# A change to a kernel

A Trainium2 kernel in raw Bass. Each change is traced through the code before it is run; then its result is given, and at the end why.

## The inputs

From the reference program:

~~~python
kernel_name = 'mk_gnn_preln_d2_gnn_r8_b52c8a'
~~~

The reference program's inputs, by name, type and shape:

~~~text
x: float32 [6250, 128]
src: int32 [106250]
dst: int32 [106250]
edge_attr_128: float32 [106250, 128]
edge_weight: float32 [106250]
L0_gnn_W_msg: float32 [384, 128]
L0_gnn_W_self: float32 [128, 128]
L1_gnn_W1_l: float32 [128, 128]
L1_gnn_b1_l: float32 [128]
L1_gnn_W1_r: float32 [128, 128]
L1_gnn_W2_l: float32 [128, 128]
L1_gnn_b2_l: float32 [128]
L1_gnn_W2_r: float32 [128, 128]
~~~

## The kernel

This version passes the check below. Parts that the changes do not touch are left out, as marked.

~~~python
from contextlib import ExitStack
import concourse.bass as bass
from concourse import mybir
P = 128
NODES, EDGES, FEATS = 6250, 106250, 128
BLOCKS = -(-NODES // P)
USED = BLOCKS * P
TILES = 13
CHUNK = P * TILES
CHUNKS = -(-EDGES // CHUNK)
LINE = CHUNKS * TILES
ACC = (BLOCKS + 1) * P
PAD_NODE = ACC - 1
EPS = 1e-5
UNROLL = 7
STEPS = BLOCKS // UNROLL
PARTS = ((0, 4), (4, 3))
KEYS = BLOCKS
GROUP = 5
GCOLS = GROUP * KEYS
GROUPS = 20
NCHUNK = GROUPS * GROUP
BANKS = GROUPS // 2
BCOLS = 2 * GCOLS
HALF = GROUPS // 2
HNODES = HALF * GROUP
COUNTED = 63
HALVES = 2 * COUNTED
SUPER = 7
SNODES = SUPER * HNODES
SUPERS = 18
SEGMENTS = ((0, 2), (2, 4), (4, 6), (6, 7))
MIX_AT = {3: 0, 6: 1, 8: 2, 11: 3, 13: 4, 16: 5}
TURN_AT = {4: 0, 7: 1, 9: 2, 12: 3, 14: 4}
POINTS = CHUNKS * GROUPS // P
RECORD = 4
TILE = P * RECORD
USES = [range(t * P // GROUPS, min(COUNTED, ((t + 1) * P - 1) // GROUPS + 1)) for t in range(POINTS)]
TILE_AT = {0: 0, **{(-(-(t * P - GROUPS + 1) // GROUPS) - 2) // 2 * 2: t for t in range(1, POINTS)}}
assert all(c > USES[t - 2][-1] for c, t in TILE_AT.items() if t >= 2) and all(c < USES[t][0] or t == 0 for c, t in TILE_AT.items())
EDGE_WORDS = TILES * FEATS + 2 * TILES
BATCHES = (((0, 4), (4, 7), (7, 10)), ((0, 3), (3, 7), (7, 10)))
NODES_AT = (2, 0)
LATE = STEPS - 2
SCALE_1 = 2048.0
assert STEPS * UNROLL == BLOCKS and CHUNKS % 2 == 0 and CHUNKS * NCHUNK >= NODES
assert BCOLS <= 512 and SUPERS * SUPER <= HALVES and SUPERS * SNODES >= USED and SCALE_1 * P ** 0.5 < 65504
assert SUPERS % 2 == 0 and COUNTED == CHUNKS - 1 and COUNTED * NCHUNK >= USED
LINES = COUNTED * NCHUNK // (2 * GROUP * GROUP)
W_I, W_J, W_E, W_SELF, W1_L, W1_R, W2_L, W2_R = range(8)
def gnn_program(nc, x, src, dst, dst_lines, factor_lines, edges, weights, biases, out):
    f32, i32, f16 = mybir.dt.float32, mybir.dt.int32, mybir.dt.float16
    ALU = mybir.AluOpType
    ACT = mybir.ActivationFunctionType
    AX = mybir.AxisListType
    PADDED = CHUNKS * CHUNK
    x_v = x.rearrange("(t p) f -> p t f", p=P)
    src_v = src[0:PADDED].rearrange("(c p j) -> c p j", p=P, j=TILES)
    dst_v = dst[0:PADDED].rearrange("(c p j) -> c p j", p=P, j=TILES)
    edge_v = edges.rearrange("(c p) w -> c p w", p=P)
    def scratch(name, shape, dt=f32):
        return nc.dram_tensor(name, shape, dt, kind="Internal").ap()
    table = [scratch(f"h_table{n}", (USED, FEATS)) for n in range(3)]
    table_v = [t.rearrange("(t p) f -> p t f", p=P) for t in table]
    record = scratch("record", (PADDED + P, RECORD))
    node_rows = scratch("node_rows", (2, COUNTED * NCHUNK))
    inv_row = scratch("inv_row", (COUNTED * NCHUNK,))
    counts = scratch("counts", (HALVES, P, KEYS * HNODES), f16)
    ctx = ExitStack()
    ctx.enter_context(nc.allow_non_contiguous_dma(reason="a few thousand integers, once"))
    with ctx:
        def sb(name, shape, dt=f32):
            return ctx.enter_context(nc.sbuf_tensor(name, shape, dt))
        def ps(name, width=512):
            return ctx.enter_context(nc.psum_tensor(name, [P, width], f32))
        def sem(name):
            return ctx.enter_context(nc.semaphore(name))
        x_sb = sb("x_sb", [P, BLOCKS, FEATS])
        h_all = sb("h_all", [P, BLOCKS * FEATS])
        h_sb = h_all[:, :].rearrange("p (t f) -> p t f", f=FEATS)
        halves = h_all[:, :].bitcast(f16).rearrange("p (t h f) -> p t h f", t=BLOCKS, h=2)
        hT = sb("hT", [P, USED])
        ACCS, ROWS = 3 * ACC, TILES * FEATS
        GATHERED = ACCS + 3 * ROWS + 2 * EDGE_WORDS
        STAGED = KEYS * HNODES // 2
        RING = SUPER * KEYS * HNODES // 2
        POINTERS = CHUNKS * GROUPS
        REGION = max(GATHERED + 2 * STAGED, GATHERED + 2 * POINTERS + 1)
        region = sb("region", [P, REGION])
        sums_all = region[:, 0:ACCS].rearrange("p (n c) -> p n c", n=3)
        accA, accE, accN = (region[:, n * ACC:(n + 1) * ACC] for n in range(3))
        z_sb = accA[:, 0:USED].rearrange("p (t f) -> p t f", f=FEATS)
        rows = [region[:, ACCS + b * ROWS:ACCS + (b + 1) * ROWS].rearrange("p (j f) -> p j f", j=TILES) for b in range(2)]
        factor_line = region[:, ACCS + ROWS:ACCS + ROWS + LINE]
        edges_at = ACCS + 2 * ROWS
        edge_sb = [region[:, edges_at + b * EDGE_WORDS:edges_at + (b + 1) * EDGE_WORDS] for b in range(2)]
        attr = [e[:, 0:ROWS].rearrange("p (j f) -> p j f", j=TILES) for e in edge_sb]
        dst_i = [e[:, ROWS:ROWS + TILES].bitcast(i32) for e in edge_sb]
        factor = [e[:, ROWS + TILES:EDGE_WORDS] for e in edge_sb]
        hots_home = region[:, GATHERED - ROWS:GATHERED]
        onehot = hots_home.rearrange("p (j f) -> p j f", j=TILES)
        staged = [region[:, GATHERED + h * STAGED:GATHERED + (h + 1) * STAGED].bitcast(f16)
                  .rearrange("p (a d) -> p a d", a=KEYS) for h in range(2)]
        def carve(home, taken, width, dt=f32, partitions=P):
            taken[0] += width
            assert taken[0] <= home.shape[1]
            part = home[0:partitions, taken[0] - width:taken[0]]
            return part if dt is f32 else part.bitcast(dt)
        late_low, late_high = [0], [0]
        low_home, high_home = region[:, ACC:ACCS], region[:, ACCS:REGION]
        ring = [carve(high_home, late_high, RING, f16), carve(low_home, late_low, RING, f16)]
        inv_deg = [carve(low_home, late_low, SNODES) for _ in range(2)]
        deg_lines = carve(high_home, late_high, COUNTED * NCHUNK // LINES, f32, LINES)
        rest_sb = carve(high_home, late_high, UNROLL * FEATS).rearrange("p (t f) -> p t f", f=FEATS)
        in_hT, in_accN, in_hots, in_staged = [0], [0], [0], [0]
        src_line, prev_line, work_a, work_b = (carve(hT, in_hT, LINE, i32) for _ in range(4))
        dst_line = carve(hT, in_hT, LINE + 1, i32)
        part_i = [carve(hT, in_hT, LINE, i32) for _ in range(2)]
        line_now = dst_line[:, 1:LINE + 1]
        record_sb = carve(accN, in_accN, RECORD * LINE).rearrange("p (q r) -> p q r", r=RECORD)
        junk = [carve(accN, in_accN, LINE) for _ in range(2)]
        iota_i = carve(accN, in_accN, GCOLS + 1, i32)
        iota_step_i = carve(accN, in_accN, P, i32)
        point_first_i = carve(accN, in_accN, POINTS, i32)
        part_i32 = carve(accN, in_accN, 1, i32)
        point_first, line_lo, in_line, line_no, node_f, node_neg = (carve(accN, in_accN, POINTS) for _ in range(6))
        base_f, top_f = carve(accN, in_accN, CHUNKS, f32, 1), carve(accN, in_accN, CHUNKS, f32, 1)
        span_i = carve(accN, in_accN, CHUNKS, i32, 1)
        below_f = carve(accN, in_accN, POINTS)
        dst_parts = [carve(hots_home, in_hots, LINE // 2 + 1).bitcast(f16) for _ in range(2)]
        row_pick = carve(hots_home, in_hots, POINTS * P // 2).bitcast(f16).rearrange("p (t v) -> p t v", v=P)
        iota_step = carve(hots_home, in_hots, P // 2).bitcast(f16)
        staged_home = region[:, GATHERED:REGION]
        group_size = carve(staged_home, in_staged, POINTERS, f32, 1)
        below_row = carve(staged_home, in_staged, POINTERS + 1, f32, 1)
        GW = GCOLS + 1 + P
        GHOTS, OWN = 2 * GROUPS, 2
        in_h = [0]
        ghot_all = carve(h_all, in_h, GROUPS * GW // 2, f16)
        tile_raw = carve(h_all, in_h, TILE)
        tile_words = tile_raw.rearrange("p (e r) -> p e r", r=RECORD)
        tiles = [carve(h_all, in_h, TILE).rearrange("p (r k) -> p r k", r=RECORD) for t in range(2)]
        own_hot = carve(h_all, in_h, NCHUNK // 2, f16)
        own_weight = carve(h_all, in_h, NCHUNK)
        node_sb = [carve(h_all, in_h, 2 * NCHUNK, f32, 1) for b in range(2)]
        sums_sb = carve(h_all, in_h, 2 * P)
        def ghot(k):
            at = k * GW
            return ghot_all[:, at:at + GCOLS], ghot_all[:, at + GCOLS + 1:at + GW]
        src_i = [sb(f"src_i{b}", [P, TILES], i32) for b in range(2)]
        dst_rel = [sb(f"dst_rel{b}", [P, TILES]) for b in range(2)]
        first_edge = sb("first_edge", [P, POINTS], i32)
        first_key = sb("first_key", [P, POINTS])
        w_sb = sb("w_sb", [P, 8, FEATS])
        bias_sb = sb("bias_sb", [P, 2, FEATS])
        iota_h = sb("iota_h", [P, GCOLS + 1], f16)
        ident = sb("ident", [P, P])
        ones = sb("ones", [P, P])
        ones_h = sb("ones_h", [P, 2], f16)
        eps_col = sb("eps_col", [P, 1])
        part_col = sb("part_col", [P, 1])
        pad_rec = sb("pad_rec", [P, RECORD])
        line_first = sb("line_first", [P, 1])
        tests = sb("tests", [1, 3])
        fast_row = sb("fast_row", [1, 1], i32)
        unsorted = sb("unsorted", [P, 1])
        line_min, line_max = sb("line_min", [P, 1]), sb("line_max", [P, 1])
        win_row = sb("win_row", [1, CHUNKS + 1, 2], i32)
        base_bc = sb("base_bc", [P, CHUNKS])
        stats = sb("stats", [P, 2 * UNROLL, 6])
        meanvar = sb("meanvar", [P, BLOCKS, 2])
        top_parts = sb("top_parts", [P, len(SEGMENTS)])
        std = sb("std", [P, BLOCKS])
        rstd = sb("rstd", [P, BLOCKS])
        shift = sb("shift", [P, BLOCKS])
        top_col = sb("top_col", [P, 1])
        top_one = sb("top_one", [1, 1])
        top_bits = sb("top_bits", [P, 1], i32)
        scale_bits = sb("scale_bits", [P, 1], i32)
        unscale = sb("unscale", [P, 1])
        mark = sb("mark", [1, 2])
        table_mark = sb("table_mark", [1, len(SEGMENTS)])
        pool_turn = sb("pool_turn", [P, 1])
        psAE, psNS = ps("psAE", 1024), ps("psNS", 1024)
        psA, psE, psN = psAE[:, 0:512], psAE[:, 512:1024], psNS[:, 0:512]
        psS = psNS[:, 512:1024]
        psW = [ps(f"psW{n}", 1024) for n in range(2)]
        psB = [psW[n // 2][:, n % 2 * 512:n % 2 * 512 + 512] for n in range(4)]
        psC = (psB, [psE, psN, psS])
        turn_bank = [psN[:, :], psS[:, :]]
        ps_nodes = psB[3][0:1, 0:2 * NCHUNK]
        ps_tile = psB[3]
        SUMS_AT = 2 * P
        ps_rest = psB[2:4]
        scaled = scale_bits[:, :].bitcast(f32)
        psL = [psW[0], psW[1], psAE, psNS]
        def below_bank(t):
            return psNS[0:1, t * P:(t + 1) * P] if t < 8 else psAE[0:1, (t - 8) * P:(t - 7) * P]
        const_in = sem("const_in")
        x_in = [sem(f"x_in{s}") for s in range(STEPS)]
        line_in = sem("line_in")
        factor_in = sem("factor_in")
        consts = sem("consts")
        v_self = sem("v_self")
        parts_i = sem("parts_i")
        parts_f = sem("parts_f")
        pads_made = sem("pads_made")
        record_made = sem("record_made")
        lines_f, picks_base = sem("lines_f"), sem("picks_base")
        unsorted_ready = sem("unsorted_ready")
        slow_self = sem("slow_self")
        record_out = sem("record_out")
        span_v, span_t = sem("span_v"), sem("span_t")
        windows = sem("windows")
        picks = sem("picks")
        lined = sem("lined")
        line_read = [sem("line_read_v"), sem("line_read_a")]
        below_v, below_t, below_ready = sem("below_v"), sem("below_t"), sem("below_ready")
        test_t = sem("test_t")
        own_made, own_read = sem("own_made"), sem("own_read")
        fast_ready = sem("fast_ready")
        RUNS = ("main", "general")
        acc_zero = [sem(f"acc_zero_{r}") for r in RUNS]
        src_in = [[sem(f"src_in_{r}{b}") for b in range(2)] for r in RUNS]
        meta_in = [[sem(f"meta_in_{r}{b}") for b in range(2)] for r in RUNS]
        rows_in = [[sem(f"rows_in_{r}{b}") for b in range(2)] for r in RUNS]
        hot_ready = [sem(f"hot_ready_{r}") for r in RUNS]
        win_done = [sem(f"win_done_{r}") for r in RUNS]
        rows_used = [sem(f"rows_used_{r}") for r in RUNS]
        rel_ready = [sem(f"rel_ready_{r}") for r in RUNS]
        added = [sem(f"added_{r}") for r in RUNS]
        turns = [sem(f"turns_{r}") for r in RUNS]
        stats_ready = [sem(f"stats_ready{p}") for p in range(2)]
        var_ready = [sem(f"var_ready{p}") for p in range(2)]
# ... lines 235 to 248 left out
        node_in = sem("node_in")
        deg_in, inv_made, inv_out = sem("deg_in"), sem("inv_made"), sem("inv_out")
        staged_n = sem("staged_n")
        counts_out = [sem(f"counts_out{h}") for h in range(2)]
        PASSES = (1, 2)
# ... lines 254 to 272 left out
        def row(t3, t):
            return t3[:, bass.ds(t, 1), :].rearrange("p a f -> p (a f)")
        def tile_parts(c):
            out, k = [], 0
            while k < GROUPS:
                t, at = divmod(c * GROUPS + k, P)
                n = min(GROUPS - k, P - at)
                out.append((t, at, k, n))
                k += n
            return out
        def pairs(engine, step):
            step(0, True, False)
            with engine.Fori(1, CHUNKS // 2 - 1) as i:
                step(i, False, False)
            step(CHUNKS // 2 - 1, False, True)
        @block.sync
        def _(sp):
# ... lines 290 to 296 left out
            def load_sources(g, b, c):
                sp.dma_start(src_i[b][:, :], src_v[bass.ds(c, 1), :, :].rearrange("a p j -> p (a j)")).then_inc(src_in[g][b], 16)
            def load_edges(g, b, c):
                sp.dma_start(edge_sb[b][:, :], edge_v[bass.ds(c, 1), :, :].rearrange("a p n -> p (a n)")).then_inc(meta_in[g][b], 16)
            def load_targets(g, b, c):
                sp.dma_start(dst_i[b], dst_v[bass.ds(c, 1), :, :].rearrange("a p j -> p (a j)")).then_inc(meta_in[g][b], 16)
# ... lines 303 to 315 left out
            for c in range(CHUNKS):
                b = c % 2
                if c + 2 < CHUNKS:
# ... lines 319 to 321 left out
                    load_edges(0, b, c + 2)
                if c < COUNTED:
                    for h in range(2):
                        sp.wait_ge(staged_n, c * BANKS + (h + 1) * (BANKS // 2))
                        sp.dma_start(counts[c * 2 + h, :, :], staged[h].rearrange("p a d -> p (a d)")).then_inc(counts_out[h], 16)
                    sp.wait_ge(node_kept, c + 1)
                    sp.dma_start(node_rows[:, c * NCHUNK:(c + 1) * NCHUNK].rearrange("(a r) n -> a r n", a=1),
                                 node_sb[b].rearrange("a (r n) -> a r n", r=2)).then_inc(node_out[b], 16)
            for b in range(2):
# ... lines 331 to 333 left out
            with sp.If(fast):
                sp.dma_start(accN[:, 0:COUNTED * NCHUNK], node_rows[0:1, :].to_broadcast([P, COUNTED * NCHUNK])).then_inc(node_in, 16)
                for h in range(2):
                    sp.wait_ge(counts_out[h], 16 * COUNTED)
                sp.dma_start(deg_lines, node_rows[1, :].rearrange("(p n) -> p n", p=LINES)).then_inc(deg_in, 16)
                def load_counts(p, k):
                    sp.dma_start(ring[k % 2].rearrange("p (c n) -> p c n", c=SUPER),
                                 counts[k * SUPER:(k + 1) * SUPER, :, :].rearrange("c p n -> p c n")).then_inc(ring_in[p][k % 2], 16)
                def load_inverse(p, k):
                    sp.dma_start(inv_deg[k % 2], inv_row[k * SNODES:(k + 1) * SNODES].rearrange("(a n) -> a n", a=1)
                                 .to_broadcast([P, SNODES])).then_inc(inv_in[p][k % 2], 16)
                sp.wait_ge(added[0], CHUNKS + 1)
                load_counts(1, 0)
                sp.wait_ge(inv_made, 2)
                sp.dma_start(inv_row.rearrange("(p n) -> p n", p=LINES), deg_lines).then_inc(inv_out, 16)
                sp.wait_ge(inv_out, 16)
                for p in PASSES:
# ... lines 351 to 355 left out
                    else:
                        sp.wait_ge(super_done[1], SUPERS - 1)
                        load_counts(2, 0)
                        sp.wait_ge(super_read[1], SUPERS + 1)
                        load_inverse(2, 0)
                        sp.wait_ge(super_done[1], SUPERS)
                        load_counts(2, 1)
                        sp.wait_ge(super_read[1], SUPERS + 2)
                        load_inverse(2, 1)
                    for k in range(2, SUPERS):
                        sp.wait_ge(super_done[p], k - 1)
                        load_counts(p, k)
                        sp.wait_ge(super_read[p], k + 1)
                        load_inverse(p, k)
            with sp.Else():
                for h in range(2):
                    sp.wait_ge(counts_out[h], 16 * COUNTED)
                for p in range(3):
                    if p == 0:
# ... lines 375 to 378 left out
                    def load_meta(b, c):
                        (load_edges if p == 0 else load_targets)(1, b, c)
# ... lines 381 to 423 left out
            def rows_of(g, b, from_table):
                for j in range(TILES):
                    pool.indirect_dma_start(
                        out=rows[b][:, j, :], out_offset=None, in_=from_table[:, :],
                        in_offset=bass.IndirectOffsetOnAxis(ap=src_i[b][:, j:j + 1], axis=0),
                    ).then_inc(rows_in[g][b], 16)
            def gather_tile(t):
                if t == 0:
                    pool.wait_ge(firsts_ready, 1)
                    pool.wait_ge(record_out, 32)
                    pool.wait_ge(h_turned[0], BLOCKS)
                else:
                    pool.wait_ge(tile_turned, t)
                pool.indirect_dma_start(
                    out=tile_raw, out_offset=None, in_=record[:, :],
                    in_offset=bass.IndirectOffsetOnAxis(ap=first_edge[:, t:t + 1], axis=0),
                ).then_inc(tile_in, 16)
# ... lines 441 to 461 left out
                def step(i, first):
                    for b in range(2):
                        pool.wait_ge(turns[1], i * 2 + (p * (CHUNKS + 1) + b + 1))
                        pool.wait_ge(src_in[1][b], i * 16 + (p * CHUNKS // 2 + 1) * 16)
                        if not first:
                            pool.wait_ge(rows_used[1], i * 2 + (p * CHUNKS + b - 1))
                        pool.tensor_tensor(pool_turn[:, :], eps_col[:, :], eps_col[:, :], ALU.add).then_inc(turns[1], 1)
                        rows_of(1, b, from_table)
# ... lines 470 to 493 left out
        def _(act):
            act.wait_ge(consts, 12)
            def deviations(p, i):
                act.wait_ge(var_ready[p], i * UNROLL + UNROLL)
                at = bass.ds(i * UNROLL, UNROLL)
                nc.scalar.activation(std[:, at], meanvar[:, at, 1], ACT.Sqrt, bias=eps_col[:, 0:1]).then_inc(std_ready[p], 1)
            def normal_rows(p, i, to):
                act.wait_ge(norm_ready[p], i + 1)
                for k in range(UNROLL):
                    t = i * UNROLL + k
                    nc.scalar.activation(row(to, t), row(x_sb, t), ACT.Relu, bias=shift[:, bass.ds(t, 1)],
                                         scale=rstd[:, bass.ds(t, 1)]).then_inc(h_ready[p], 1)
            def high_half(p, i):
                at = bass.ds(i * UNROLL, UNROLL)
                act.wait_ge(h_ready[p], i * UNROLL + UNROLL)
                nc.scalar.activation(halves[:, at, 0, :], z_sb[:, at, :], ACT.Copy,
                                     scale=SCALE_1 if p == 1 else scaled[:, 0:1]).then_inc(halves_hi[p], 1)
# ... lines 511 to 531 left out
            def keep_sums(c):
                act.wait_ge(win_done[0], c + 1)
                if c:
                    act.wait_ge(sums_turned, c)
                nc.scalar.activation(sums_sb, psA[:, 0:2 * P], ACT.Copy).then_inc(sums_kept, 1)
            def keep_tile(t):
                act.wait_ge(tile_turned, t + 1)
                if t >= 2:
                    act.wait_ge(ghot_ready, (USES[t - 2][-1] + 1) * GHOTS)
                    act.wait_ge(own_ready, (USES[t - 2][-1] + 1) * OWN)
                nc.scalar.activation(tiles[t % 2].rearrange("p r k -> p (r k)"), ps_tile, ACT.Copy).then_inc(tile_kept, 1)
            def keep_counts(c, m, lo, hi):
                act.wait_ge(counted, c * 3 + (m + 1))
                for k in range(lo, hi):
                    h, at = k // (BANKS // 2), k % (BANKS // 2) * 2 * GROUP
                    if k % (BANKS // 2) == 0 and c:
                        act.wait_ge(counts_out[h], c * 16)
                    nc.scalar.activation(staged[h][:, :, at:at + 2 * GROUP], psC[(c + m) % 2][k - lo][:, 0:BCOLS].rearrange("p (d a) -> p a d", a=KEYS),
                                         ACT.Copy).then_inc(staged_n, 1)
            def keep_nodes(c, m):
                act.wait_ge(counted, c * 3 + (m + 1))
                if c >= 2:
                    act.wait_ge(node_out[c % 2], c // 2 * 16)
                nc.scalar.activation(node_sb[c % 2], ps_nodes, ACT.Copy).then_inc(node_kept, 1)
            for c in range(CHUNKS):
                keep_sums(c)
                if c == COUNTED:
                    break
                if c == 0:
# ... lines 561 to 597 left out
        def _(pe):
# ... lines 599 to 602 left out
            def turn(p, lo, hi):
                for s in range(lo, hi):
                    for q, (at, width) in enumerate(PARTS):
                        first = s * UNROLL + at
                        pe.wait_ge(h_ready[p], first + width)
                        if s:
                            pe.wait_ge(hT_ready[p], first + width - UNROLL)
                        for n in range(width):
                            last = nc.tensor.transpose(turn_bank[q][:, n * P:(n + 1) * P], (h_sb if p == 0 else z_sb)[:, first + n, :], ident[:, :])
                        last.then_inc(h_turned[p], width)
            TERMS = {0: ((accA, W_J), (accE, W_E), (accN, W_I)),
                     1: ((hT, W1_R), (accA, W1_L)), 2: ((hT, W2_R), (accA, W2_L))}
            def products(s, q, terms, bank):
                at, width = PARTS[q]
                for n in range(width):
                    columns = slice((s * UNROLL + at + n) * P, (s * UNROLL + at + n + 1) * P)
                    for k, (frm, w) in enumerate(terms):
                        last = nc.tensor.matmul(bank[:, n * FEATS:(n + 1) * FEATS], frm[:, columns], w_sb[:, w, :],
                                                start=(k == 0), stop=(k == len(terms) - 1))
                return last
            def mix(p, s):
                for q, (at, width) in enumerate(PARTS):
                    if s:
                        pe.wait_ge(mix_read[p], (s - 1) * UNROLL + at + width)
                    products(s, q, TERMS[p], psB[q]).then_inc(mixed[p], width)
# ... lines 628 to 650 left out
            for s in range(STEPS):
                for q, (at, width) in enumerate(PARTS):
                    if s >= 2:
                        pe.wait_ge(own_read, (s - 2) * UNROLL + at + width)
                    for n in range(width):
                        t = s * UNROLL + at + n
                        last = nc.tensor.matmul(psB[s % 2 * 2 + q][:, n * FEATS:(n + 1) * FEATS], hT[:, t * P:(t + 1) * P], w_sb[:, W_SELF, :],
                                                start=True, stop=True)
                    last.then_inc(own_made, width)
            pe.wait_ge(own_read, BLOCKS)
            pe.wait_ge(fast_ready, 1)
            def sum_kind(n, lhs):
                for j in range(TILES):
                    last = nc.tensor.matmul(psA[:, n * P:(n + 1) * P], lhs(j), onehot[:, j, :], start=(j == 0), stop=(j == TILES - 1))
                return last
            def node_sums(c):
                pe.wait_ge(own_ready, (c + 1) * OWN)
                if c:
                    pe.wait_ge(node_kept, c)
                nc.tensor.matmul(ps_nodes[:, 0:NCHUNK], ones[:, 0:1], own_weight, start=True, stop=True)
                nc.tensor.matmul(ps_nodes[:, NCHUNK:2 * NCHUNK], ones_h[:, 0:1], own_hot,
                                 start=True, stop=True)
            def both_of(b, j):
                at, apart = ACCS + b * ROWS + j * FEATS, 2 * ROWS + b * (EDGE_WORDS - ROWS)
                return region[:, at:at + 2 * apart].rearrange("p (n f) -> p n f", n=2)[:, :, 0:FEATS]
            def turn_sums(c):
                pe.wait_ge(sums_kept, c + 1)
                for n in range(2):
                    last = nc.tensor.transpose(psA[:, SUMS_AT + n * P:SUMS_AT + (n + 1) * P], sums_sb[:, n * P:(n + 1) * P], ident[:, :])
                last.then_inc(sums_turned, 1)
            def turn_tile(t):
                pe.wait_ge(tile_rel, t + 1)
                for r in range(RECORD):
                    last = nc.tensor.transpose(ps_tile[:, r * P:(r + 1) * P], tile_words[:, :, r], ident[:, :])
                last.then_inc(tile_turned, 1)
            def sum_chunk(c):
                b = c % 2
                pe.wait_ge(meta_in[0][b], (c // 2 + 1) * 16)
                pe.wait_ge(hot_ready[0], c + 1)
                pe.wait_ge(rows_in[0][b], (c // 2 + 1) * (16 * TILES))
                for j in range(TILES):
                    done = nc.tensor.matmul(psA[:, 0:2 * P].rearrange("p (n f) -> p n f", n=2), onehot[:, j, :], both_of(b, j),
                                            start=(j == 0), stop=(j == TILES - 1))
                done.then_inc(win_done[0], 1)
# ... lines 695 to 711 left out
            for c in range(CHUNKS):
                sum_chunk(c)
                if c == COUNTED:
                    turn_sums(c)
                    break
                if c == 0:
                    turn_tile(0)
                for m, (lo, hi) in enumerate(BATCHES[c % 2]):
# ... lines 720 to 722 left out
                    if c and c in TILE_AT and m == 1:
                        pe.wait_ge(staged_n, c * BANKS + BATCHES[0][0][1])
                        turn_tile(TILE_AT[c])
            pe.wait_ge(staged_n, COUNTED * BANKS)
            pe.wait_ge(node_kept, COUNTED)
            fast = pe.value_load(fast_row[0:1, 0:1], min_val=0, max_val=1)
            def mix_first():
                for s in range(STEPS + 2):
                    if s < STEPS:
                        pe.wait_ge(sums_ready[0], s + 1)
                        for q, (at, width) in enumerate(PARTS):
                            if s >= 2:
                                pe.wait_ge(mix_read[0], (s - 2) * UNROLL + at + width)
                            products(s, q, TERMS[0], psB[s % 2 * 2 + q]).then_inc(mixed[0], width)
                    if 2 <= s < LATE + 2:
                        turn(1, s - 2, s - 1)
                pe.wait_ge(mix_read[0], BLOCKS)
            def sum_super(p, k):
                r = k % 2
                pe.wait_ge(ring_in[p][r], (k // 2 + 1) * 16)
                pe.wait_ge(super_read[p], k + 1)
                tiles = ring[r].rearrange("p (c a d) -> p c a d", c=SUPER, a=KEYS)
                for a in range(BLOCKS):
                    if a % UNROLL == 0 and k == 0:
                        pe.wait_ge(halves_lo[p], a // UNROLL + 1)
                    for n in range(2):
                        last = nc.tensor.matmul((psA, psE)[r][:, 0:SNODES].rearrange("p (c d) -> p c d", c=SUPER), halves[:, a, n, :], tiles[:, :, a, :],
                                                start=(a == 0 and n == 0), stop=(a == BLOCKS - 1 and n == 1))
                last.then_inc(super_done[p], 1)
            with pe.If(fast):
                pe.wait_ge(added[0], CHUNKS + 1)
                mix_first()
                for p in PASSES:
                    for k in range(SUPERS):
                        sum_super(p, k)
                        if k == 0:
# ... lines 759 to 762 left out
                            pe.wait_ge(hT_ready[p], BLOCKS)
                        if k in MIX_AT:
                            pe.wait_ge(super_read[p], -(-(MIX_AT[k] + 1) * UNROLL * P // SNODES) + 2)
                            mix(p, MIX_AT[k])
                        if k == SUPERS - 2:
                            for q in range(2):
                                products(STEPS - 1, q, TERMS[p][:1], ps_rest[q]).then_inc(rested[p], 1)
                        if p == 1 and k in TURN_AT:
                            turn(2, TURN_AT[k], TURN_AT[k] + 1)
                    if p == 1:
                        turn(2, 5, 6)
                    pe.wait_ge(super_read[p], SUPERS + 2)
                    for q, (at, width) in enumerate(PARTS):
                        pe.wait_ge(mix_read[p], (STEPS - 2) * UNROLL + at + width)
# ... lines 777 to 785 left out
                def sum_window(p, b):
                    sums = [(0, lambda j: rows[b][:, j, :])] + [(1, lambda j: attr[b][:, j, :])] * (p == 0) + [(2, lambda j: ones[:, :])] * (p < 2)
                    for n, lhs in sums:
                        last = sum_kind(n, lhs)
                    return last
# ... lines 791 to 797 left out
                            def window():
                                pe.reg_add(wins, wins, 1)
                                count = pe.snap(wins, min_val=1, max_val=3 * CHUNKS * BLOCKS)
                                pe.wait_ge(rows_in[1][b], (i + (p * CHUNKS // 2 + 1)) * (16 * TILES))
                                if p == 0:
                                    pe.wait_ge(meta_in[1][b], (i + 1) * 16)
                                pe.wait_ge(hot_ready[1], count)
                                return sum_window(p, b)
# ... lines 806 to 826 left out
        def _(dve):
            chain = [0]
            def settle(instruction):
                chain[0] += 1
                instruction.then_inc(v_self, 1)
                dve.wait_ge(v_self, chain[0])
            def stats_of(p, s):
                if s >= 2:
                    dve.wait_ge(var_ready[p], (s - 1) * UNROLL)
                for t in range(s * UNROLL, (s + 1) * UNROLL):
                    nc.vector.bn_stats(stats[:, t % (2 * UNROLL), :], x_sb[:, t, :]).then_inc(stats_ready[p], 1)
                dve.wait_ge(stats_ready[p], (s + 1) * UNROLL)
                for t in range(s * UNROLL, (s + 1) * UNROLL):
                    nc.vector.bn_aggr(meanvar[:, t, :], stats[:, t % (2 * UNROLL), :]).then_inc(var_ready[p], 1)
            def scales_of(p, s):
                at = slice(s * UNROLL, (s + 1) * UNROLL)
                dve.wait_ge(std_ready[p], s + 1)
                settle(nc.vector.reciprocal(rstd[:, at], std[:, at]))
                nc.vector.scalar_tensor_tensor(out=shift[:, at], in0=meanvar[:, at, 0], scalar=-1.0, in1=rstd[:, at],
                                               op0=ALU.mult, op1=ALU.mult).then_inc(norm_ready[p], 1)
# ... lines 847 to 872 left out
            nc.vector.tensor_reduce(line_min[:, :], line_now, AX.X, ALU.min).then_inc(span_v, 1)
            nc.vector.tensor_reduce(line_max[:, :], line_now, AX.X, ALU.max).then_inc(span_v, 1)
            nc.vector.tensor_scalar(work_b, src_line, P - 1, None, ALU.bitwise_and).then_inc(parts_i, 1)
            settle(nc.vector.tensor_scalar(work_a, src_line, P.bit_length() - 1, None, ALU.arith_shift_right))
# ... lines 877 to 879 left out
            dve.wait_ge(span_t, 2)
            for to, at, op in ((base_f, 0, ALU.min), (top_f, P, ALU.max)):
                nc.vector.tensor_reduce(to[:, :], psS[0:1, at:at + P].rearrange("a (c n) -> a c n", n=2), AX.X, op).then_inc(span_v, 1)
            dve.wait_ge(span_v, 4)
            settle(nc.vector.tensor_scalar(top_f[:, :], top_f[:, :], float(NODES - 1), None, ALU.min))
            nc.vector.memset(win_row[:, CHUNKS:, :], 0).then_inc(windows, 1)
            nc.vector.tensor_scalar(win_row[:, 0:CHUNKS, 1], base_f[:, :], 0.0, float(NODES - 1), ALU.max, ALU.min).then_inc(windows, 1)
            settle(nc.vector.tensor_tensor(span_i[:, :], top_f[:, :], base_f[:, :], ALU.subtract))
            settle(nc.vector.tensor_scalar(span_i[:, :], span_i[:, :], P.bit_length() - 1, None, ALU.arith_shift_right))
            nc.vector.tensor_scalar(win_row[:, 0:CHUNKS, 0], span_i[:, :], 0, BLOCKS, ALU.max, ALU.min).then_inc(windows, 1)
            dve.wait_ge(span_t, 3)
            nc.vector.tensor_copy(base_bc[:, :], psN[:, 0:CHUNKS]).then_inc(windows, 1)
# ... lines 892 to 901 left out
            settle(nc.vector.scalar_tensor_tensor(out=in_line[:, :], in0=line_no[:, :], scalar=float(LINE), in1=in_line[:, :],
                                                  op0=ALU.mult, op1=ALU.add))
            nc.vector.tensor_scalar(first_edge[:, :], in_line[:, :], float(EDGES), 0.0, ALU.min, ALU.max).then_inc(firsts_ready, 1)
            nc.vector.tensor_copy(below_f[:, :], in_line[:, :]).then_inc(below_v, 1)
            nc.vector.memset(below_row[:, POINTERS:], float(EDGES)).then_inc(below_ready, 1)
            dve.wait_ge(below_t, POINTS)
            for lo, hi, bank in ((0, 8 * P, psNS), (8 * P, POINTERS, psAE)):
                nc.vector.tensor_scalar(below_row[:, lo:hi], bank[0:1, 0:hi - lo], float(EDGES), 0.0, ALU.min, ALU.max).then_inc(below_ready, 1)
            dve.wait_ge(below_ready, 3)
            settle(nc.vector.tensor_tensor(junk[0], line_now, dst_line[:, 0:LINE], ALU.is_lt))
            nc.vector.tensor_reduce(unsorted[:, :], junk[0], AX.X, ALU.max).then_inc(unsorted_ready, 1)
            settle(nc.vector.tensor_tensor(group_size[:, :], below_row[:, 1:POINTERS + 1], below_row[:, 0:POINTERS], ALU.subtract))
            settle(nc.vector.tensor_reduce(tests[0:1, 0:1], group_size[:, :], AX.X, ALU.max))
            dve.wait_ge(windows, 4)
            settle(nc.vector.tensor_reduce(tests[0:1, 2:3], win_row[:, 0:CHUNKS, 0], AX.X, ALU.max))
            dve.wait_ge(test_t, 1)
            settle(nc.vector.tensor_reduce(tests[0:1, 1:2], psE[0:1, 0:P], AX.X, ALU.max))
            for n, most in enumerate((float(P), 0.0, 0.0)):
                settle(nc.vector.tensor_scalar(tests[0:1, n:n + 1], tests[0:1, n:n + 1], most, None, ALU.is_le))
            nc.vector.tensor_reduce(fast_row[:, :], tests[0:1, :], AX.X, ALU.min).then_inc(fast_ready, 1)
            for s in range(STEPS):
                for q, (at, width) in enumerate(PARTS):
                    x_part = x_sb[:, s * UNROLL + at:s * UNROLL + at + width, :].rearrange("p t f -> p (t f)")
                    dve.wait_ge(own_made, s * UNROLL + at + width)
                    nc.vector.tensor_tensor(x_part, x_part, psB[s % 2 * 2 + q][:, 0:width * FEATS], ALU.add).then_inc(own_read, width)
            def keep_turned(p, lo, hi):
                for i in range(lo, hi):
                    for q, (at, width) in enumerate(PARTS):
                        dve.wait_ge(h_turned[p], i * UNROLL + (at + width))
                        nc.vector.tensor_copy(hT[:, (i * UNROLL + at) * P:(i * UNROLL + at + width) * P],
                                              turn_bank[q][:, 0:width * P]).then_inc(hT_ready[p], width)
            next_more, next_base = dve.alloc_register("next_more"), dve.alloc_register("next_base")
            def load_window(c):
                _, (more, base) = nc.values_load_multi_w_load_instructions(
                    win_row[0:1, bass.ds(c, 1), :].rearrange("a c n -> a (c n)"), engines=[dve.engine], min_val=0, max_val=NODES - 1,
                    skip_runtime_bounds_check_because="both were clamped to these bounds when the row was written")
                dve.reg_mov(next_more, more)
                dve.reg_mov(next_base, base)
            def relative(g, b, c, pair):
                dve.wait_ge(meta_in[g][b], pair * 16 + 16)
                nc.vector.tensor_scalar(dst_rel[b][:, :], dst_i[b], base_bc[:, bass.ds(c, 1)], None,
                                        ALU.subtract).then_inc(rel_ready[g], 1)
            def build_hots(g, b, weighted=True):
                for j in range(TILES):
                    last = nc.vector.tensor_scalar(onehot[:, j, :], iota_h[:, 0:P], dst_rel[b][:, j:j + 1],
                                                   factor[b][:, j:j + 1] if weighted else None, ALU.is_equal,
                                                   *([ALU.mult] if weighted else []))
                last.then_inc(hot_ready[g], 1)
            def node_hots(c):
                if c:
                    dve.wait_ge(node_kept, c)
                for t, at, k, n in tile_parts(c):
                    shape = [P, n, GROUP]
                    last = nc.vector.tensor_tensor(own_hot[:, k * GROUP:(k + n) * GROUP].rearrange("p (k n) -> p k n", n=GROUP),
                                                   iota_h[:, 0:GCOLS:KEYS].unsqueeze(1).to_broadcast(shape),
                                                   tiles[t % 2][:, 1, at:at + n].unsqueeze(2).to_broadcast(shape), ALU.is_equal)
                last.then_inc(own_ready, 1)
            def node_weights(c):
                dve.wait_ge(own_ready, c * OWN + 1)
                for t, at, k, n in tile_parts(c):
                    hot, weight = (o[:, k * GROUP:(k + n) * GROUP].rearrange("p (k n) -> p k n", n=GROUP) for o in (own_hot, own_weight))
                    last = nc.vector.tensor_tensor(weight, hot, tiles[t % 2][:, 3, at:at + n].unsqueeze(2).to_broadcast([P, n, GROUP]), ALU.mult)
                last.then_inc(own_ready, 1)
            def relate_tile(t):
                dve.wait_ge(tile_in, (t + 1) * 16)
                nc.vector.tensor_scalar(tile_words[:, :, 0:2], tile_words[:, :, 0:2], first_key[:, t:t + 1], None, ALU.subtract).then_inc(tile_rel, 1)
            def count_groups(c):
                def record_of(k, r):
                    t, at = divmod(c * GROUPS + k, P)
                    return tiles[t % 2][:, r, at:at + 1]
# ... lines 972 to 989 left out
            def window_base(c):
                _, (base,) = nc.values_load_multi_w_load_instructions(
                    win_row[0:1, c, 1:2], engines=[dve.engine], min_val=0, max_val=NODES - 1,
                    skip_runtime_bounds_check_because="it was clamped to these bounds when the row was written")
                return base
            def add_sums(c, base):
                dve.wait_ge(sums_turned, c + 1)
                if c == 0:
                    dve.wait_ge(acc_zero[0], 2)
                dve.wait_ge(added[0], c + 1)
                to = sums_all[:, 0:2, bass.ds(base, P)]
                nc.vector.tensor_tensor(to, to, psA[:, SUMS_AT:SUMS_AT + 2 * P].rearrange("p (n f) -> p n f", n=2), ALU.add).then_inc(added[0], 1)
            for c in range(CHUNKS):
# ... lines 1003 to 1007 left out
                if c in TILE_AT:
                    relate_tile(TILE_AT[c])
                if c < COUNTED:
                    count_groups(c)
                base = window_base(c)
# ... lines 1013 to 1016 left out
            def low_half(p, i):
                at = bass.ds(i * UNROLL, UNROLL)
                dve.wait_ge(halves_hi[p], i + 1)
                nc.vector.scalar_tensor_tensor(out=halves[:, at, 1, :], in0=z_sb[:, at, :], scalar=SCALE_1 if p == 1 else scaled[:, 0:1],
                                               in1=halves[:, at, 0, :], op0=ALU.mult, op1=ALU.subtract).then_inc(halves_lo[p], 1)
            def weigh_own(s):
                columns = slice(s * UNROLL * P, (s + 1) * UNROLL * P)
                nc.vector.tensor_tensor(accN[:, columns], accN[:, columns], hT[:, columns], ALU.mult).then_inc(sums_ready[0], 1)
            def first_rows():
                for s in range(STEPS + 2):
                    if s < STEPS:
                        for q, (at, width) in enumerate(PARTS):
                            x_part = x_sb[:, s * UNROLL + at:s * UNROLL + at + width, :].rearrange("p t f -> p (t f)")
                            dve.wait_ge(mixed[0], s * UNROLL + at + width)
                            nc.vector.tensor_tensor(x_part, x_part, psB[s % 2 * 2 + q][:, 0:width * FEATS], ALU.add).then_inc(mix_read[0], width)
                    if 1 <= s <= STEPS:
                        scales_of(1, s - 1)
# ... lines 1034 to 1040 left out
            def bias_of(p, width):
                return bias_sb[:, p - 1, :].unsqueeze(1).to_broadcast([P, width, FEATS])
            def mixed_rows(p, s):
                for q, (at, width) in enumerate(PARTS):
                    t = s * UNROLL + at
                    dve.wait_ge(mixed[p], t + width)
                    nc.vector.tensor_tensor(z_sb[:, t:t + width, :], psB[q][:, 0:width * FEATS].rearrange("p (t f) -> p t f", f=FEATS),
                                            bias_of(p, width), ALU.add).then_inc(mix_read[p], width)
            def keep_rest(p):
                for q, (at, width) in enumerate(PARTS):
                    dve.wait_ge(rested[p], q + 1)
                    nc.vector.tensor_tensor(rest_sb[:, at:at + width, :], ps_rest[q][:, 0:width * FEATS].rearrange("p (t f) -> p t f", f=FEATS),
                                            bias_of(p, width), ALU.add).then_inc(rest_kept[p], 1)
            def last_rows(p):
                for q, (at, width) in enumerate(PARTS):
                    t = (STEPS - 1) * UNROLL + at
                    dve.wait_ge(rest_kept[p], q + 1)
                    dve.wait_ge(mixed[p], t + width)
                    nc.vector.tensor_tensor(z_sb[:, t:t + width, :], psB[q][:, 0:width * FEATS].rearrange("p (t f) -> p t f", f=FEATS),
                                            rest_sb[:, at:at + width, :], ALU.add).then_inc(mix_read[p], width)
            def keep_sums(p, k):
                dve.wait_ge(inv_in[p][k % 2], (k // 2 + 1) * 16)
                dve.wait_ge(super_done[p], k + 1)
                nc.vector.scalar_tensor_tensor(out=accA[:, k * SNODES:(k + 1) * SNODES], in0=(psA, psE)[k % 2][:, 0:SNODES],
                                               scalar=1.0 / SCALE_1 if p == 1 else unscale[:, 0:1], in1=inv_deg[k % 2],
                                               op0=ALU.mult, op1=ALU.mult).then_inc(super_read[p], 1)
            def soft_max_of(lo, hi):
                dve.wait_ge(mix_read[2], hi * UNROLL)
                nc.vector.tensor_reduce(shift[:, lo * UNROLL:hi * UNROLL], z_sb[:, lo * UNROLL:hi * UNROLL, :], AX.X, ALU.max,
                                        negate=True).then_inc(soft_max, 1)
            def output(n, lo, hi):
                dve.wait_ge(soft_ln, n + 1)
                at = slice(lo * UNROLL, hi * UNROLL)
                nc.vector.tensor_tensor(shift[:, at], shift[:, at], std[:, at], ALU.subtract).then_inc(soft_shift, 1)
                dve.wait_ge(soft_shift, n + 1)
                with dve.Fori(lo, hi) as i:
                    for k in range(UNROLL):
                        t = i * UNROLL + k
                        nc.vector.scalar_tensor_tensor(out=row(z_sb, t), in0=row(z_sb, t), scalar=shift[:, bass.ds(t, 1)],
                                                       in1=row(x_sb, t), op0=ALU.add, op1=ALU.add).then_inc(out_ready, 1)
            def top_of(n):
                lo, hi = SEGMENTS[n]
                dve.wait_ge(h_ready[2], hi * UNROLL)
                nc.vector.tensor_reduce(top_parts[:, n:n + 1], z_sb[:, lo * UNROLL:hi * UNROLL, :].rearrange("p t f -> p (t f)"),
                                        AX.X, ALU.max).then_inc(top_v, 1)
            dve.wait_ge(fast_ready, 1)
            fast = dve.value_load(fast_row[0:1, 0:1], min_val=0, max_val=1)
            settled = chain[0]
            with dve.If(fast):
# ... lines 1090 to 1092 left out
                dve.wait_ge(deg_in, 16)
                nc.vector.tensor_scalar(deg_lines, deg_lines, 1.0, None, ALU.max).then_inc(inv_made, 1)
                dve.wait_ge(inv_made, 1)
                nc.vector.reciprocal(deg_lines, deg_lines).then_inc(inv_made, 1)
                for p in PASSES:
                    nc.vector.memset(mark[:, p - 1:p], 0.0).then_inc(super_read[p], 2)
                first_rows()
                parts = len(SEGMENTS)
                for p in PASSES:
                    for k in range(SUPERS):
                        keep_sums(p, k)
                        if k == 0:
                            keep_turned(p, LATE if p == 1 else STEPS - 1, STEPS)
                        if k in MIX_AT:
                            s = MIX_AT[k]
                            mixed_rows(p, s)
                            if p == 2 and s % 2 == 1:
# ... lines 1110 to 1112 left out
                            if p == 1 and s and s % 2 == 0:
                                top_of(s // 2 - 1)
                        if k == SUPERS - 2:
                            keep_rest(p)
                        if p == 1 and k in TURN_AT:
                            keep_turned(2, TURN_AT[k], TURN_AT[k] + 1)
                    if p == 1:
                        keep_turned(2, 5, 6)
# ... lines 1121 to 1128 left out
                    dve.wait_ge(top_v, parts)
                    nc.vector.tensor_reduce(top_col[:, :], top_parts[:, :], AX.X, ALU.max).then_inc(top_v, 1)
                    dve.wait_ge(top_t, 1)
                    nc.vector.tensor_reduce(top_one[:, :], psB[0][0:1, 0:P], AX.X, ALU.max).then_inc(top_v, 1)
                    dve.wait_ge(top_t, 2)
                    nc.vector.tensor_scalar(top_bits[:, :].bitcast(f32), psB[0][:, 0:1], 2.0 ** -60, None, ALU.max).then_inc(top_v, 1)
                    dve.wait_ge(top_v, parts + 3)
                    nc.vector.tensor_scalar(top_bits[:, :], top_bits[:, :], 0x7F800000, None, ALU.bitwise_and).then_inc(top_v, 1)
# ... lines 1137 to 1142 left out
            with dve.Else():
# ... lines 1144 to 1156 left out
                            def build():
                                dve.wait_ge(rel_ready[1], dve.snap(wins, min_val=0, max_val=3 * CHUNKS * BLOCKS) + 1)
                                build_hots(1, b, p == 0)
                            def add(at, last_window=False):
                                dve.reg_add(wins, wins, 1)
                                count = dve.snap(wins, min_val=1, max_val=3 * CHUNKS * BLOCKS)
                                dve.wait_ge(win_done[1], count)
                                dve.wait_ge(acc_zero[1], (3, 5, 6)[p])
                                dve.wait_ge(added[1], count)
                                to = sums_all[:, lo:hi:by, bass.ds(at, P)]
                                if last_window:
                                    nc.vector.memset(mark[:, :], 0.0).then_inc(rows_used[1], 1)
                                nc.vector.tensor_tensor(to, to, psA[:, 0:3 * P].rearrange("p (n f) -> p n f", n=3)[:, lo:hi:by, :], ALU.add).then_inc(added[1], 1)
                            def at(w):
                                return nc.s_assert_within(base + w * P, 0, USED, skip_runtime_bounds_check_because=
                                                          "the last window starts at or below the chunk's greatest destination")
# ... lines 1173 to 1190 left out
                segment_sums(1)
                nc.vector.tensor_scalar(accN[:, 0:USED], accN[:, 0:USED], 1.0, None, ALU.max).then_inc(slow_self, 1)
                dve.wait_ge(slow_self, 1)
                nc.vector.reciprocal(accN[:, 0:USED], accN[:, 0:USED]).then_inc(slow_self, 1)
# ... lines 1195 to 1207 left out
def kernel(x, src, dst, edge_attr_128, edge_weight, L0_gnn_W_msg, L0_gnn_W_self, L1_gnn_W1_l, L1_gnn_b1_l,
# ... lines 1209 to 1212 left out
    def padded(a, rows, value=0):
        a = np.asarray(a)
        full = np.full((rows,) + a.shape[1:], value, a.dtype)
        full[:a.shape[0]] = a
        return full
# ... lines 1218 to 1220 left out
    before = np.concatenate([np.zeros(1, lines.dtype), lines[:-1, -1]])
    w_msg = np.asarray(L0_gnn_W_msg)
    factors = padded(edge_weight, edges)
    arrays = {
# ... lines 1225 to 1228 left out
        "factor_lines": factors.reshape(P, LINE),
        "edges": np.concatenate([padded(edge_attr_128, edges).reshape(-1, TILES * FEATS), dst_padded.view(np.float32).reshape(-1, TILES),
                                 factors.reshape(-1, TILES)], axis=1),
        "weights": np.stack([w_msg[:P], w_msg[P:2 * P], w_msg[2 * P:], np.asarray(L0_gnn_W_self)]
                            + [np.asarray(w).T for w in (L1_gnn_W1_l, L1_gnn_W1_r, L1_gnn_W2_l, L1_gnn_W2_r)]),
        "biases": np.ascontiguousarray(np.broadcast_to(np.stack([np.asarray(L1_gnn_b1_l), np.asarray(L1_gnn_b2_l)]), (P, 2, FEATS))),
    }
    nc = bacc.Bacc("TRN2", target_bir_lowering=False, num_devices=1)
    aps = [nc.dram_tensor(k, a.shape, mybir.dt.from_np(a.dtype), kind="ExternalInput").ap() for k, a in arrays.items()]
    out = nc.dram_tensor("out", (BLOCKS * P, FEATS), mybir.dt.float32, kind="ExternalOutput").ap()
# ... lines 1239 to 1242 left out
~~~

## The check

Each version is built for the chip and then run in the instruction-level simulator with its race detector on. The run must end, and the outputs must be finite and agree with the reference within bounds. A version can fail by a data race, a semaphore race, a deadlock, NaN or inf, wrong values, a read of memory that it has not written, or a refusal by the build. The simulator fills memory that was never written with NaN and refuses most reads of bytes that still belong to an earlier tile.

## Change 1, to the kernel above

~~~diff
--- before.py
+++ after.py
@@ -26,12 +26,12 @@
 HNODES = HALF * GROUP
 COUNTED = 63
 HALVES = 2 * COUNTED
-SUPER = 7
+SUPER = 9
 SNODES = SUPER * HNODES
-SUPERS = 18
+SUPERS = 14
 SEGMENTS = ((0, 2), (2, 4), (4, 6), (6, 7))
-MIX_AT = {3: 0, 6: 1, 8: 2, 11: 3, 13: 4, 16: 5}
-TURN_AT = {4: 0, 7: 1, 9: 2, 12: 3, 14: 4}
+MIX_AT = {2: 0, 4: 1, 6: 2, 8: 3, 10: 4, 12: 5}
+TURN_AT = {3: 0, 5: 1, 7: 2, 9: 3, 11: 4}
 POINTS = CHUNKS * GROUPS // P
 RECORD = 4
 TILE = P * RECORD
@@ -85,7 +85,7 @@
         STAGED = KEYS * HNODES // 2
         RING = SUPER * KEYS * HNODES // 2
         POINTERS = CHUNKS * GROUPS
-        REGION = max(GATHERED + 2 * STAGED, GATHERED + 2 * POINTERS + 1)
+        REGION = max(GATHERED + 2 * STAGED, GATHERED + 2 * POINTERS + 1, ACCS + RING)
         region = sb("region", [P, REGION])
         sums_all = region[:, 0:ACCS].rearrange("p (n c) -> p n c", n=3)
         accA, accE, accN = (region[:, n * ACC:(n + 1) * ACC] for n in range(3))
@@ -110,8 +110,8 @@
         low_home, high_home = region[:, ACC:ACCS], region[:, ACCS:REGION]
         ring = [carve(high_home, late_high, RING, f16), carve(low_home, late_low, RING, f16)]
         inv_deg = [carve(low_home, late_low, SNODES) for _ in range(2)]
-        deg_lines = carve(high_home, late_high, COUNTED * NCHUNK // LINES, f32, LINES)
-        rest_sb = carve(high_home, late_high, UNROLL * FEATS).rearrange("p (t f) -> p t f", f=FEATS)
+        deg_lines = sb("deg_lines", [LINES, COUNTED * NCHUNK // LINES])[:, :]
+        rest_sb = sb("rest_sb", [P, UNROLL, FEATS])
         in_hT, in_accN, in_hots, in_staged = [0], [0], [0], [0]
         src_line, prev_line, work_a, work_b = (carve(hT, in_hT, LINE, i32) for _ in range(4))
         dst_line = carve(hT, in_hT, LINE + 1, i32)
~~~

### Trace

1. The hunks in order.
   - Constants: `SUPER` 7→9 and `SUPERS` 18→14, so `SNODES` goes 350→450. `MIX_AT` and `TURN_AT` get new trip numbers.
   - `REGION` gains a third term, `ACCS + RING`. This moves the end of `region` and lengthens both halves of `ring`.
   - `deg_lines` and `rest_sb` leave `high_home` and become SBUF tensors of their own.
   - Users touched: `ring`, `inv_deg`, psA/psE, `accA`, and the semaphores `super_done`, `super_read`, `ring_in` and `inv_in`.

2. Asserts and shapes.
   - `BLOCKS` = 49, `USED` = 6272, `CHUNKS` = 64, `HNODES` = 50, `HALVES` = 126.
   - 14·9 = 126 ≤ 126, 14·450 = 6300 ≥ 6272, and 14 is even, so the asserts hold.
   - `counts[k * SUPER:(k + 1) * SUPER]` ends at 126 for k = 13. `inv_row[...]` ends at 6300, its exact length.
   - `accA[:, k * SNODES:(k + 1) * SNODES]` ends at 6300, below 6400.

3. The matmul in `sum_super`. The moving operand is `tiles[:, :, a, :]`, [128, 9, 50], or 450 columns. The output `(psA, psE)[r][:, 0:SNODES]` is 1800 bytes, inside one 2 KiB bank. The Trainium skill limits a matmul output to 512 fp32 in one bank, so 450 is legal. The ring has 9·49·50 = 22050 f16, exactly 11025 words, so the bitcast and rearrange divide evenly.

4. Do the carves fit?
   - `ACCS` = 19200 and `GATHERED` = 19200 + 3·1664 + 2·1690 = 27572.
   - The old `REGION` is max(30022, 30133) = 30133. The new term is 19200 + 11025 = 30225.
   - `high_home` is 11025 words and `ring[0]` takes all of it. Leaving the other two there would have tripped the assert; they have moved.
   - `low_home` is 12800 words; 11025 + 900 = 11925 fits.

5. SBUF total in words per partition.
   - `x_sb`, `h_all` and `hT`: 18816. With `region`: 49041.
   - Sources, targets and firsts add 72; weights and biases 1280; `iota_h` 123; `ident` and `ones` 256: 50772.
   - The small columns and rows up to `line_max` add 15, `win_row` 130, `base_bc` 64, `stats` 84, `meanvar` 98: 51163.
   - `top_parts` 4, `std`/`rstd`/`shift` 147, five single columns, the marks and `pool_turn` 7: 51326.
   - `deg_lines` 50 and `rest_sb` 896: 52272 words, or 209088 bytes.
   - Usable space is about 208 KiB, leaving about 3,700 bytes. Rounding some 45 small tensors up to 32 bytes costs under 1.5 KiB, so it fits.

6. `ring[0]` now covers words 19200 to 30225, all of `staged` and the old `below_row`. Can `load_counts(1, 0)` overwrite a live byte?
   - Before it, sync runs `sp.wait_ge(counts_out[h], 16 * COUNTED)` for both h, so every read of `staged` has landed.
   - `sp.wait_ge(added[0], CHUNKS + 1)` covers the gathered rows, the hots and edge buffers, and the much earlier VectorE reads of `below_row`.
   - The DMA fills every word of the ring before `ring_in` is met, so words 30133 to 30225 are not read unwritten.

7. `ring[1]` now spans words 6400 to 17425, and `inv_deg` 17425 to 18325, deeper into `accN` (12800 to 19200). Before, they ended at 14975 and 15675. The first mix reads `accE` and `accN` of every block. The waits before `load_counts(1, 1)` and the first `load_inverse` of pass 1 lie in the omitted lines 351 to 355. The old `ring[1]` already covered all of `accE`, so a sufficient wait there had to follow the last block's mix. The old `inv_deg` needed only `accN` blocks 2 and 3; the new one needs blocks 5 and 6. That the same wait guards `inv_deg` cannot be read from print; no printed line contradicts it.

8. Ring rotation.
   - `load_counts(p, k)` waits for `super_done[p]` ≥ k − 1, so super k − 2, the last user of slot k % 2, is finished. `load_inverse` waits for `super_read[p]` ≥ k + 1; with the initial 2, that is k − 1 reads, super k − 2 included.
   - For pass 2, slot 0 waits for `super_done[1]` ≥ 13 (super 12, the last even one) and slot 1 for 14. The inverse waits are 15 and 16, or 13 and 14 reads.
   - `ring_in` reaches 7·16 per slot; k = 12 and 13 ask for 112. All of these follow the constants.

9. `MIX_AT` against the sums. PE waits for ceil((s+1)·896/450) + 2.
   - s = 0 at k = 2: ceil(1.99) = 2 sums, so supers 0 and 1.
   - s = 3 at k = 8: ceil(7.96) = 8 sums, supers 0 to 7.
   - s = 5 at k = 12: ceil(11.95) = 12 sums, supers 0 to 11.
   - VectorE makes all of these before it waits for that `mixed`, so no cycle arises.

10. Does `mixed_rows` clobber sums, since `z_sb` lies on `accA`? Block 0 writes columns 0 to 896. Super 1 wrote 450 to 900, so 896 to 900 remain for block 1. At k = 2, `keep_sums` writes from 900 up before `mixed_rows(p, 0)`. Block 5 ends at 5376; super 12 starts at 5400. Nothing written later falls below a mixed block's end.

11. Can `keep_sums(p, 0)`, now 450 columns wide, hit h that is still wanted? `super_done` for k = 0 follows `halves_lo` for all seven steps, so the halves are made. The late turns read blocks 5 and 6 in pass 1, block 6 in pass 2: columns 4480 and up. `keep_turned` follows on VectorE before super 1.

12. `TURN_AT` puts block s at k = 2s + 3, one trip after its mix. PE runs `sum_super(1, 3)`, then `turn(2, 0)` waits on `h_ready[2]`, fed through `mixed_rows(1, 0)`, which VectorE issues at k = 2. VectorE's `keep_turned(2, 0)` comes at its own k = 3. Overwriting hT block s is safe because `mix(1, s)` has completed before `h_ready[2]`. `turn(2, 5, 6)` stays after the loop, past the mix of block 5 at k = 12.

13. `k == SUPERS - 2` is now 12, coinciding with `MIX_AT[12]`, as 16 did before. On both engines the mix comes first, in psB[0:2], then the rest in psB[2:4]. `keep_rest` writes the separate `rest_sb`, read by `last_rows` after `rest_kept`. Between passes PE waits for `super_read[p]` ≥ 16, which is 2 + 14.

14. New names. `deg_lines` is [126, 50], sliced to an AP, filled by the DMA that `deg_in` signals before VectorE reads it. `rest_sb` is indexed as `rest_sb[:, at:at + width, :]`, valid on a three-dimensional tensor. Both start at partition 0.

15. Weighing. Space, shapes, rotation and trip tables all close. The riskiest new access is the wider `ring[0]` over `staged`, closed by the two `counts_out[h]` waits with `added[0]`. The deeper `inv_deg` in `accN` leaves some doubt because its wait is unseen. The forecast is that the version passes.

Verdict before the run: it passes the check (chance of passing: 88 in 100).

### Result

The version passed the check.

## Why change 1 passed

A near version failed with a data race:

~~~text
RaceCondition: Single-core race (core 0)
WRITE(region) without proper synchronization with prior op WRITE(region) that updates node_in to 16, but this WRITE only waited on node_in >= 0. Both are SDMA packets (numbered per (queue, engine) ring, over the whole run, in the order their producers registered them): prior is packets on HWDGE queue of SP (qSPDynamicHW) engines 0,1,2,3,4,5,6,7,8,9,10,11,12,13,14,15 (#339 on engine 0); current is packets on HWDGE queue of SP (qSPDynamicHW) engines 0,1,2,3,4,5,6,7,8,9,10,11,12,13 (#340 on engine 0): the two DMAs spray these bytes over their engines differently (or the simulator does not know wh [cut]
[cut]
~~~

From that version to this one:

~~~diff
--- before.py
+++ after.py
@@ -111,5 +111,5 @@
         ring = [carve(high_home, late_high, RING, f16), carve(low_home, late_low, RING, f16)]
         inv_deg = [carve(low_home, late_low, SNODES) for _ in range(2)]
-        deg_lines = carve(low_home, late_low, COUNTED * NCHUNK // LINES, f32, LINES)
+        deg_lines = sb("deg_lines", [LINES, COUNTED * NCHUNK // LINES])[:, :]
         rest_sb = sb("rest_sb", [P, UNROLL, FEATS])
         in_hT, in_accN, in_hots, in_staged = [0], [0], [0], [0]
~~~

`deg_lines` is where this resize could most easily have broken. With `SUPER` at 9, `ring[0]` fills `high_home` exactly (11025 words), so `deg_lines` had to leave it. The line that keeps it right is `deg_lines = sb("deg_lines", [LINES, COUNTED * NCHUNK // LINES])[:, :]`.

The near version carved it from `low_home` after `ring[1]` and both `inv_deg` slots: offset 11925, `region` words 18325 to 18375. Sync first starts the broadcast into `accN[:, 0:COUNTED * NCHUNK]`, words 12800 to 19100, with `.then_inc(node_in, 16)`. Between it and the `deg_lines` load it waits only on `counts_out`. The 50 words therefore have two unordered DMA writes.

The message fits: both writes are to `region`, on SP's queue; the prior one updates `node_in` to 16, and the current one waited on `node_in` >= 0. Its 14 engines match 126 partitions, likely the `deg_lines` load, which the message does not name.

The deciding rule is the Trainium skill's DMA page: DMAs on one queue or engine are not ordered, so two that write the same bytes need a completion wait between them. In the kernel before the change, `deg_lines` lay in `high_home`, beyond `accN`. The passing version gives it separate memory, so no `node_in` wait is needed.

The trace in hindsight. The outcome was right, but the reason the near version isolates was not given. Step 14 decided `deg_lines` by checking shape, `deg_in` and start partition; it did not compare the new home with the `node_in` broadcast, and step 15 named the wider `ring[0]` as riskiest. The separate tensor does close the risk of a race with that broadcast, and step 5's total, recounted at 52272 words or 209088 bytes, covers it.

Step 1 is wrong in one clause: the new `REGION` term only makes room, and it is `SUPER`, through `RING`, that lengthens both halves of `ring`. Step 7 rested on the omitted lines 351 to 355, and step 12 leaned partly on omitted code that feeds `h_ready[2]`. The pass settles step 7's doubt for the simulator's run: no race on `inv_deg` was reported. A chip run is not run.

To carry over. When a resize pushes a small buffer out of its overlay, compare its new words with every DMA destination still in flight when its own load starts: two DMA writes issued in turn on one queue need a completion wait or separate bytes.
